# A change to a kernel

A Trainium2 kernel in Tile for eight cores. Each change is traced through the code before it is run; then its result is given, and at the end why.

## The reference

~~~python
import numpy as np
import jax
import jax.numpy as jnp
def _softmax(x, axis=-1):
    return jax.nn.softmax(x, axis=axis)
def _gelu(x):
    return jax.nn.gelu(x, approximate=True)
def _silu(x):
    return jax.nn.silu(x)
def _sigmoid(x):
    return jax.nn.sigmoid(x)
def _layernorm(x, axis=-1, eps=1e-05):
    m = jnp.mean(x, axis=axis, keepdims=True)
    v = jnp.var(x, axis=axis, keepdims=True)
    return (x - m) / jnp.sqrt(v + eps)
def _scatter_add(tgt, idx, src, axis=0):
    return tgt.at[idx].add(src)
def _segment_sum(src, seg, n):
    return jax.ops.segment_sum(src, seg, n)
kernel_name = 'mk_adj_preln_d2_adj_r2_700eb2'
def setup_float32(seed: int=0):
    np.random.seed(seed)
    _w = jnp.asarray
    def _rec_inputs():
        import jax
        import jax.numpy as jnp
        _gk = jax.random.key(0)
        x = -0.001003 + 1 * jax.random.normal(jax.random.fold_in(_gk, 1), (6144, 128), jnp.float32)
        _w = (1.0 + jnp.arange(6144, dtype=jnp.float32)) ** (-0.5)
        _w = _w / _w.mean()
        _pij = jnp.clip(0.000325521 * _w[:, None] * _w[None, :], 0.0, 1.0)
        _a = jax.random.uniform(jax.random.fold_in(_gk, 2), (6144, 6144)) < _pij
        _a = jnp.logical_or(_a, jnp.eye(6144, dtype=bool))
        _af = _a.astype(jnp.float32)
        _af = _af * jax.random.uniform(jax.random.fold_in(_gk, 3), (6144, 6144), jnp.float32, 0.05, 1)
        adj = _af
        return (x, adj)
    x, adj = _rec_inputs()
    def _L0_gnn_setup():
        import jax, jax.numpy as jnp
        import numpy as np
        TAU = 1.0
        EPS = 1e-10
        LN_EPS = 1e-05
        def _layernorm(x, g, b):
            m = jnp.mean(x, axis=-1, keepdims=True)
            v = jnp.mean((x - m) ** 2, axis=-1, keepdims=True)
            return (x - m) * jax.lax.rsqrt(v + LN_EPS) * g + b
        key = jax.random.key(0)
        N, D = (6144, 128)
        ks = jax.random.split(key, 12)
        s = 1.0 / np.sqrt(D)
        inp = {'x': jax.random.normal(ks[0], (N, D), jnp.float32), 'adj': jax.random.uniform(ks[1], (N, N), jnp.float32), 'u': jax.random.uniform(ks[2], (N, 2), jnp.float32), 'W1': jax.random.normal(ks[3], (D, D), jnp.float32) * s, 'b1': jnp.zeros((D,), jnp.float32), 'W2': jax.random.normal(ks[4], (D, D), jnp.float32) * s, 'b2': jnp.zeros((D,), jnp.float32), 'Wg': jax.random.normal(ks[5], (2 * D, D), jnp.float32) * s, 'bg': jnp.zeros((D,), jnp.float32), 'Wn': jax.random.normal(ks[6], (D, 2), jnp.float32) * s, 'bn': jnp.zeros((2,), jnp.float32), 'g_in': jnp.ones((D,), jnp.float32), 'b_in': jnp.zeros((D,), jnp.float32), 'g_out': jnp.ones((D,), jnp.float32), 'b_out': jnp.zeros((D,), jnp.float32)}
        return inp
    _L0_gnn_all = _L0_gnn_setup()
    _L0_gnn_in = {k: v for k, v in _L0_gnn_all.items() if k in ('u', 'W1', 'b1', 'W2', 'b2', 'Wg', 'bg', 'Wn', 'bn', 'g_in', 'b_in', 'g_out', 'b_out')}
    del _L0_gnn_all
    def _L1_gnn_setup():
        import jax, jax.numpy as jnp
        import numpy as np
        N, DIN, DOUT = (4096, 128, 128)
        NEG = -9000000000000000.0
        ALPHA = 0.2
        key = jax.random.key(0)
        kx, ka, kw, ks, kr = jax.random.split(key, 5)
        X = jax.random.normal(kx, (N, DIN), dtype=jnp.float32)
        A = (jax.random.uniform(ka, (N, N)) < 0.01).astype(jnp.float32)
        A = A.at[jnp.arange(N), jnp.arange(N)].set(1.0)
        lim_w = float(np.sqrt(6.0 / (DIN + DOUT)))
        W = jax.random.uniform(kw, (DOUT, DIN), jnp.float32, -lim_w, lim_w)
        b = jnp.zeros((DOUT,), jnp.float32)
        lim_a = float(np.sqrt(6.0 / (DOUT + 1)))
        a_s = jax.random.uniform(ks, (DOUT, 1), jnp.float32, -lim_a, lim_a)
        a_r = jax.random.uniform(kr, (DOUT, 1), jnp.float32, -lim_a, lim_a)
        return {'X': X, 'A': A, 'W': W, 'b': b, 'a_s': a_s, 'a_r': a_r}
    _L1_gnn_all = _L1_gnn_setup()
    _L1_gnn_in = {k: v for k, v in _L1_gnn_all.items() if k in ('W', 'b', 'a_s', 'a_r')}
    del _L1_gnn_all
    return {'x': x, 'adj': adj, 'L0_gnn_u': _L0_gnn_in['u'], 'L0_gnn_W1': _L0_gnn_in['W1'], 'L0_gnn_b1': _L0_gnn_in['b1'], 'L0_gnn_W2': _L0_gnn_in['W2'], 'L0_gnn_b2': _L0_gnn_in['b2'], 'L0_gnn_Wg': _L0_gnn_in['Wg'], 'L0_gnn_bg': _L0_gnn_in['bg'], 'L0_gnn_Wn': _L0_gnn_in['Wn'], 'L0_gnn_bn': _L0_gnn_in['bn'], 'L0_gnn_g_in': _L0_gnn_in['g_in'], 'L0_gnn_b_in': _L0_gnn_in['b_in'], 'L0_gnn_g_out': _L0_gnn_in['g_out'], 'L0_gnn_b_out': _L0_gnn_in['b_out'], 'L1_gnn_W': _L1_gnn_in['W'], 'L1_gnn_b': _L1_gnn_in['b'], 'L1_gnn_a_s': _L1_gnn_in['a_s'], 'L1_gnn_a_r': _L1_gnn_in['a_r']}
def reference_float32(x, adj, L0_gnn_u, L0_gnn_W1, L0_gnn_b1, L0_gnn_W2, L0_gnn_b2, L0_gnn_Wg, L0_gnn_bg, L0_gnn_Wn, L0_gnn_bn, L0_gnn_g_in, L0_gnn_b_in, L0_gnn_g_out, L0_gnn_b_out, L1_gnn_W, L1_gnn_b, L1_gnn_a_s, L1_gnn_a_r):
    import jax
    import jax.numpy as jnp
    def _L0_gnn_ref(x, adj, u, W1, b1, W2, b2, Wg, bg, Wn, bn, g_in, b_in, g_out, b_out):
        import jax, jax.numpy as jnp
        import numpy as np
        TAU = 1.0
        EPS = 1e-10
        LN_EPS = 1e-05
        def _layernorm(x, g, b):
            m = jnp.mean(x, axis=-1, keepdims=True)
            v = jnp.mean((x - m) ** 2, axis=-1, keepdims=True)
            return (x - m) * jax.lax.rsqrt(v + LN_EPS) * g + b
        residual = x
        x_norm = _layernorm(x, g_in, b_in)
        logits = x_norm @ Wn + bn
        gumbel = -jnp.log(-jnp.log(jnp.clip(u, EPS, 1.0)) + EPS)
        y_soft = jax.nn.softmax((logits + gumbel) / TAU, axis=-1)
        hard = jax.nn.one_hot(jnp.argmax(y_soft, axis=-1), 2, dtype=y_soft.dtype)
        y = hard + y_soft - jax.lax.stop_gradient(y_soft)
        gate = y[:, 1]
        sel_adj = adj * gate[:, None] * gate[None, :]
        view1 = x_norm
        view2 = sel_adj @ x_norm
        fusion_gate = jax.nn.sigmoid(jnp.concatenate([view1, view2], axis=-1) @ Wg + bg)
        fused = fusion_gate * (view1 @ W1 + b1) + (1.0 - fusion_gate) * (view2 @ W2 + b2)
        return _layernorm(fused + residual, g_out, b_out)
    def _L1_gnn_ref(X, A, W, b, a_s, a_r):
        import jax, jax.numpy as jnp
        import numpy as np
        N, DIN, DOUT = (4096, 128, 128)
        NEG = -9000000000000000.0
        ALPHA = 0.2
        H = X @ W.T + b
        s = H @ a_s
        r = H @ a_r
        e = jax.nn.leaky_relu(A * s + A * r.T, negative_slope=ALPHA)
        masked = jnp.where(A > 0, e, NEG)
        att = jax.nn.softmax(masked, axis=1)
        H_out = att @ H
        return H_out
    h = jnp.maximum(_layernorm(x, axis=-1), 0.0)
    x = x + _L0_gnn_ref(h, adj, L0_gnn_u, L0_gnn_W1, L0_gnn_b1, L0_gnn_W2, L0_gnn_b2, L0_gnn_Wg, L0_gnn_bg, L0_gnn_Wn, L0_gnn_bn, L0_gnn_g_in, L0_gnn_b_in, L0_gnn_g_out, L0_gnn_b_out)
    h = jnp.maximum(_layernorm(x, axis=-1), 0.0)
    x = x + _L1_gnn_ref(h, adj, L1_gnn_W, L1_gnn_b, L1_gnn_a_s, L1_gnn_a_r)
    return x
_drawn_inputs = setup_float32
def setup_float32(seed=0):
    import zlib
    import numpy as np
    out = dict(_drawn_inputs(seed))
    spreads = {'L0_gnn_b1': (0.0, 0.1),
     'L0_gnn_b2': (0.0, 0.1),
     'L0_gnn_bg': (0.0, 0.508),
     'L0_gnn_bn': (0.0, 0.1),
     'L0_gnn_g_in': (1.0, 0.2),
     'L0_gnn_b_in': (0.0, 0.1),
     'L0_gnn_g_out': (1.0, 0.2),
     'L0_gnn_b_out': (0.0, 0.1),
     'L1_gnn_b': (0.0, 0.1)}
    factors = {}
    for name, (base, spread) in spreads.items():
        noise = np.random.default_rng([zlib.crc32(name.encode()), seed]).standard_normal(out[name].shape)
        drawn = base * np.exp(spread * noise) if base else spread * noise
        out[name] = jnp.asarray(drawn.astype(out[name].dtype))
    for name, factor in factors.items():
        out[name] = (out[name] * factor).astype(out[name].dtype)
    return out
def setup_inputs():
    return {k: jnp.asarray(v).astype(jnp.bfloat16) for k, v in setup_float32(0).items()}
def reference(**inputs):
    out = reference_float32(**{k: v.astype(jnp.float32) for k, v in inputs.items()})
    return jax.tree.map(lambda v: v.astype(jnp.bfloat16), out)
~~~

## The kernel

This version passes the check below.

~~~python
import heapq
from concourse import mybir
import concourse.bass as bass
A = mybir.AluOpType
F = mybir.ActivationFunctionType
BF = mybir.dt.bfloat16
F32 = mybir.dt.float32
R8 = ("core_a", "core_b", "hbm")
NT = 6
NJ = 48
HW = 132
NA = 4
def input_shard_spec():
    return {"adj": (R8, None), "x": (R8, None), "L0_gnn_u": (R8, None)}
def row(ap):
    return ap.rearrange("(o d) -> o d", o=1)
def col(ap):
    return ap.rearrange("(d o) -> d o", o=1)
def kernel(tc, ins, outs):
    nc = tc.nc
    V, S, T, G, SP = nc.vector, nc.scalar, nc.tensor, nc.gpsimd, nc.sync
    adj, out = ins["adj"], outs[0]
    groups = [list(range(8))]
    with tc.sbuf_pool(name="const", bufs=1) as cp, tc.sbuf_pool(name="big", bufs=1) as big, \
            tc.sbuf_pool(name="ep", bufs=2) as ep, tc.sbuf_pool(name="l1", bufs=3) as l1:
        def kt(shape, dt, name):
            return cp.tile(shape, dt, name=name)
        AT = big.tile([128, NT, NJ, 128], BF, name="AT")
        NM = big.tile([128, NT, NJ, 128], BF, name="NM")
        zall = big.tile([128, 8 * NT * 128], BF, name="zall")
        zv = zall[:].rearrange("p (r t d) -> p r t d", r=8, t=NT)
        hall = [big.tile([128, 8, NA, HW], BF, name="hallA"), big.tile([128, 8, NT - NA, HW], BF, name="hallB")]
        hmine = kt([128, NT, HW], BF, "hmine")
        zmine = kt([128, NT, 128], BF, "zmine")
        scr = NM[:, 2:4, :, :].rearrange("p a j q -> p (a j q)")
        pos = [0]
        def sc(dims, dt):
            n = 1
            for d in dims:
                n *= d
            w = n * (2 if dt == F32 else 1)
            ap = scr[:, pos[0]:pos[0] + w]
            pos[0] += w
            assert pos[0] <= 2 * NJ * 128
            if dt == F32:
                ap = ap.bitcast(F32)
            if len(dims) == 2:
                ap = ap.rearrange("p (a b) -> p a b", a=dims[0])
            return ap
        xb = sc([NT, 128], BF)
        ub = kt([128, NT, 2], BF, "ub")
        gin = sc([128], BF)
        bin_ = sc([128], BF)
        wnb = sc([128, 2], BF)
        bnr = kt([128, 2], BF, "bnr")
        SP.dma_start(out=xb, in_=ins["x"][:, :].rearrange("(t p) d -> p t d", p=128))
        SP.dma_start(out=ub[:], in_=ins["L0_gnn_u"][:, :].rearrange("(t p) d -> p t d", p=128))
        SP.dma_start(out=wnb, in_=ins["L0_gnn_Wn"][:, :].partition_broadcast(128))
        SP.dma_start(out=gin, in_=ins["L0_gnn_g_in"][:].partition_broadcast(128))
        SP.dma_start(out=bin_, in_=ins["L0_gnn_b_in"][:].partition_broadcast(128))
        SP.dma_start(out=bnr[:], in_=ins["L0_gnn_bn"][:].partition_broadcast(128))
        w1 = sc([128], BF)
        SP.dma_start(out=w1, in_=ins["L0_gnn_W1"][:, :])
        an = [NM[:, 4, :, :], NM[:, 5, :, :]]
        SP.dma_start(out=an[0], in_=adj[0:128, :].rearrange("p (j q) -> p j q", q=128))
        w2 = sc([128], BF)
        wg = sc([2, 128], BF)
        wl = sc([128], BF)
        asr = kt([128, 2], BF, "asr")
        bl1 = kt([128, 1], BF, "bl1")
        brow = kt([1, 4, 128], BF, "brow")
        gout = kt([128, 128], BF, "gout")
        bout = sc([128], BF)
        for k, nm in enumerate(("L0_gnn_b1", "L0_gnn_bg", "L0_gnn_b2", "L1_gnn_b")):
            SP.dma_start(out=brow[:, k, :], in_=row(ins[nm][:]))
        SP.dma_start(out=w2, in_=ins["L0_gnn_W2"][:, :])
        SP.dma_start(out=wg, in_=ins["L0_gnn_Wg"][:, :].rearrange("(k p) d -> p k d", p=128))
        SP.dma_start(out=wl, in_=ins["L1_gnn_W"][:, :])
        SP.dma_start(out=an[1], in_=adj[128:256, :].rearrange("p (j q) -> p j q", q=128))
        SP.dma_start(out=asr[:, 0:1], in_=ins["L1_gnn_a_r"][:, :])
        SP.dma_start(out=asr[:, 1:2], in_=ins["L1_gnn_a_s"][:, :])
        SP.dma_start(out=bl1[:], in_=col(ins["L1_gnn_b"][:]))
        SP.dma_start(out=gout[:], in_=ins["L0_gnn_g_out"][:].partition_broadcast(128))
        SP.dma_start(out=bout, in_=ins["L0_gnn_b_out"][:].partition_broadcast(128))
        ident = kt([128, 128], BF, "ident")
        ones = kt([128, 128], BF, "ones")
        mhalf = kt([128, NT], F32, "mhalf")
        zrow = kt([1, 400], BF, "zrow")
        G.memset(mhalf[:], -0.5)
        G.memset(ident[:], 0.0)
        G.affine_select(out=ident[:], in_=ident[:], compare_op=A.not_equal, fill=1.0, base=0,
                        pattern=[[-1, 128]], channel_multiplier=1)
        G.memset(ones[:], 1.0)
        G.memset(zrow[:], 0.0)
        G.memset(hmine[:, :, 131:132], 0.0)
        pv_ = tc.psum_pool(name="pv", bufs=2)
        pv = pv_.__enter__()
        pe_ = tc.psum_pool(name="pe", bufs=2)
        pe = pe_.__enter__()
        ph_ = tc.psum_pool(name="ph", bufs=2)
        ph = ph_.__enter__()
        def rstd(dst, var_ap, n):
            V.tensor_scalar(out=dst, in0=var_ap, scalar1=1e-5, scalar2=None, op0=A.add)
            return G.tensor_tensor(out=dst, in0=dst, in1=mhalf[:, 0:n], op=A.pow)
        def stats(src, n, st, mv, rs):
            for t in range(n):
                V.bn_stats(out=st[:, t, :], in_=src[:, t, :])
            for t in range(n):
                V.bn_aggr(out=mv[:, t, :], in_=st[:, t, :])
            return rstd(rs, mv[:, 0:n, 1], n)
        def warm(n, pw=None):
            pw = pw or pe.tile([128, 384], F32, name="pq")
            for k in range(n):
                T.matmul(pw[:], lhsT=ones[:], rhs=ones[:, None, :].to_broadcast([128, 3, 128]), start=True, stop=True)
            return pw
        pw = warm(32)
        wk = lambda n, shape: kt([128] + shape, F32, n)
        uc = wk("uc", [NT, 2])
        gd = wk("gd", [NT])
        cb = wk("cb", [4])
        st1, mv1, rs1, nm1 = wk("st1", [NT, 6]), wk("mv1", [NT, 2]), wk("rs1", [NT]), wk("nm1", [NT])
        st2, mv2, rs2 = wk("st2", [NT, 6]), wk("mv2", [NT, 2]), wk("rs2", [NT])
        dot, gate = wk("dot", [NT]), wk("gate", [NT])
        gateb = kt([128, NT], BF, "gateb")
        h = sc([NT, 128], F32)
        hb = kt([128, NT, 128], BF, "hb")
        xn = sc([NT, 128], BF)
        wd = sc([128], F32)
        wdg = sc([128], F32)
        junk = sc([128], F32)
        V.tensor_scalar(out=uc[:], in0=ub[:], scalar1=1e-10, scalar2=1.0, op0=A.max, op1=A.min)
        S.activation(out=uc[:], in_=uc[:], func=F.Ln)
        V.tensor_scalar(out=uc[:], in0=uc[:], scalar1=-1.0, scalar2=1e-10, op0=A.mult, op1=A.add)
        S.activation(out=uc[:], in_=uc[:], func=F.Ln)
        hv = [slice(0, 3), slice(3, 6)]
        for s_ in hv:
            stats(xb[:, s_, :], 3, st1[:, s_, :], mv1[:, s_, :], rs1[:, s_])
        V.tensor_tensor(out=wd, in0=wnb[:, :, 1], in1=wnb[:, :, 0], op=A.subtract)
        V.scalar_tensor_tensor(out=wdg, in0=wd, scalar=1.0, in1=gin, op0=A.mult, op1=A.mult, accum_out=cb[:, 0:1])
        V.scalar_tensor_tensor(out=junk, in0=wd, scalar=1.0, in1=bin_, op0=A.mult, op1=A.mult, accum_out=cb[:, 1:2])
        for s_ in hv:
            V.scalar_tensor_tensor(out=nm1[:, s_], in0=mv1[:, s_, 0], scalar=-1.0, in1=rs1[:, s_], op0=A.mult, op1=A.mult)
            for t in range(s_.start, s_.stop):
                S.activation(out=h[:, t, :], in_=xb[:, t, :], func=F.Relu, scale=rs1[:, t:t + 1], bias=nm1[:, t:t + 1])
        V.tensor_tensor(out=gd[:], in0=uc[:, :, 1], in1=uc[:, :, 0], op=A.subtract)
        V.tensor_tensor(out=cb[:, 2:3], in0=bnr[:, 0:1], in1=bnr[:, 1:2], op=A.subtract)
        V.tensor_tensor(out=cb[:, 2:3], in0=cb[:, 2:3], in1=cb[:, 1:2], op=A.subtract)
        V.tensor_scalar(out=gd[:], in0=gd[:], scalar1=cb[:, 2:3], scalar2=None, op0=A.add)
        V.tensor_scalar(out=cb[:, 3:4], in0=cb[:, 0:1], scalar1=-1.0, scalar2=None, op0=A.mult)
        for s_ in hv:
            hold = stats(h[:, s_, :], 3, st2[:, s_, :], mv2[:, s_, :], rs2[:, s_])
            for t in range(s_.start, s_.stop):
                V.scalar_tensor_tensor(out=junk, in0=h[:, t, :], scalar=1.0, in1=wdg, op0=A.mult, op1=A.mult,
                                       accum_out=dot[:, t:t + 1])
            V.scalar_tensor_tensor(out=dot[:, s_], in0=mv2[:, s_, 0], scalar=cb[:, 3:4], in1=dot[:, s_],
                                   op0=A.mult, op1=A.add)
        for s_ in hv:
            V.tensor_tensor(out=dot[:, s_], in0=dot[:, s_], in1=rs2[:, s_], op=A.mult)
            V.tensor_tensor(out=gate[:, s_], in0=dot[:, s_], in1=gd[:, s_], op=A.is_gt)
            for t in range(s_.start, s_.stop):
                V.tensor_scalar(out=xn[:, t, :], in0=h[:, t, :], scalar1=mv2[:, t, 0:1], scalar2=rs2[:, t:t + 1],
                                op0=A.subtract, op1=A.mult)
            V.tensor_tensor(out=xn[:, s_, :], in0=xn[:, s_, :], in1=gin[:, None, :].to_broadcast([128, 3, 128]), op=A.mult)
            V.tensor_tensor(out=xn[:, s_, :], in0=xn[:, s_, :], in1=bin_[:, None, :].to_broadcast([128, 3, 128]), op=A.add)
            for t in range(s_.start, s_.stop):
                V.tensor_scalar(out=zmine[:, t, :], in0=xn[:, t, :], scalar1=gate[:, t:t + 1], scalar2=None, op0=A.mult)
        tc.hold_ready_signals(groups, hold.ins)
        with tc.collective(replica_groups=groups, shared_outs=[zall[:]], sems=1) as cc:
            inc = cc.remote_dma_broadcast_einops(zv, zmine[:], remote_sem=cc.sems[0],
                                                 repeat="R p t d -> S p R t d")
            cc.wait_inc(cc.sems[0], inc, acquire=[zall[:]])
        for it in range(2, NT):
            SP.dma_start_transpose(out=AT[:, it, :, :], in_=adj[it * 128:(it + 1) * 128, :])
        rhs1 = kt([128, 3, 128], BF, "rhs1")
        rhs2 = kt([128, 3, 128], BF, "rhs2")
        rb = kt([1, 3, 128], BF, "rb")
        wcat = kt([128, 130], BF, "wcat")
        wsb = kt([128, 128], BF, "wsb")
        bcat = kt([1, 130], BF, "bcat")
        sb0 = kt([128, 1], F32, "sb0")
        xnT = kt([128, NT, 128], BF, "xnT")
        gbc = kt([128, NT, 128], BF, "gbc")
        x1 = kt([128, NT, 128], F32, "x1")
        for k, c1, c2 in ((0, 0.5, -0.5), (2, 0.5, 0.5)):
            S.activation(out=rhs1[:, k, :], in_=w1, func=F.Copy, scale=c1)
            S.activation(out=rhs2[:, k, :], in_=w2, func=F.Copy, scale=c2)
        S.copy(out=rhs1[:, 1, :], in_=wg[:, 0, :])
        S.copy(out=rhs2[:, 1, :], in_=wg[:, 1, :])
        G.tensor_tensor(out=x1[:], in0=xb, in1=bout[:, None, :].to_broadcast([128, NT, 128]), op=A.add)
        G.tensor_tensor(out=rb[:, 0, :], in0=brow[:, 0, :], in1=brow[:, 2, :], op=A.subtract)
        G.tensor_scalar(out=rb[:, 0, :], in0=rb[:, 0, :], scalar1=0.5, scalar2=None, op0=A.mult)
        G.tensor_copy(out=rb[:, 1, :], in_=brow[:, 1, :])
        G.tensor_tensor(out=rb[:, 2, :], in0=brow[:, 0, :], in1=brow[:, 2, :], op=A.add)
        G.tensor_scalar(out=rb[:, 2, :], in0=rb[:, 2, :], scalar1=0.5, scalar2=None, op0=A.mult)
        G.memset(wcat[:, 128:129], 0.0)
        G.memset(bcat[:, 128:129], 1.0)
        G.tensor_copy(out=bcat[:, 0:128], in_=brow[:, 3, :])
        S.copy(out=hb[:], in_=h)
        V.tensor_copy(out=gateb[:], in_=gate[:])
        with tc.psum_pool(name="ptr", bufs=2) as ptr:
            def nat(it):
                for b in range(6):
                    pt = ptr.tile([128, 8, 128], BF, name="ptr")
                    for k in range(8):
                        T.transpose(pt[:, k, :], an[it][:, b * 8 + k, :], ident[:])
                    warm(2, pw)
                    if it == 0 or b % 2:
                        S.copy(out=AT[:, it, b * 8:b * 8 + 8, :], in_=pt[:])
                    else:
                        V.tensor_copy(out=AT[:, it, b * 8:b * 8 + 8, :], in_=pt[:])
            nat(0)
            pt = ptr.tile([128, 8, 128], BF, name="ptr")
            for t in range(NT):
                T.transpose(pt[:, t, :], xn[:, t, :], ident[:])
            T.transpose(pt[:, 6, :], wl, ident[:])
            V.tensor_copy(out=xnT[:], in_=pt[:, 0:NT, :])
            V.tensor_copy(out=wcat[:, 0:128], in_=pt[:, 6, :])
            nat(1)
            for half in range(2):
                pg = pe.tile([128, 384], F32, name="pq")
                for t in range(3):
                    T.matmul(pg[:, t * 128:(t + 1) * 128], lhsT=gateb[:, 3 * half + t:3 * half + t + 1].to_broadcast([128, 128]),
                             rhs=ident[:], start=True, stop=True)
                S.copy(out=gbc[:, 3 * half:3 * half + 3, :], in_=pg[:])
            pa = pe.tile([128, 384], F32, name="pq")
            T.matmul(pa[:, 0:2], lhsT=wl, rhs=asr[:], start=True, stop=True)
            T.matmul(pa[:, 2:3], lhsT=bl1[:].to_broadcast([128, 128]), rhs=asr[:, 1:2], start=True, stop=True)
            T.matmul(pa[0:1, 4:5], lhsT=bl1[:], rhs=asr[:, 0:1], start=True, stop=True)
            S.copy(out=wcat[:, 129:130], in_=pa[:, 0:1])
            S.copy(out=wsb[:], in_=pa[:, 1:2].to_broadcast([128, 128]))
            S.copy(out=sb0[:], in_=pa[:, 2:3])
            S.copy(out=bcat[:, 129:130], in_=pa[0:1, 4:5])
        pacc_ = tc.psum_pool(name="pacc", bufs=1)
        pacc = pacc_.__enter__()
        sbc = kt([128, NT, 128], BF, "sbc")
        s025 = kt([128, NT, 128], BF, "s025")
        stf, mvf, rsf = wk("stf", [NT, 6]), wk("mvf", [NT, 2]), wk("rsf", [NT])
        stg, mvg, rsg = wk("stg", [NT, 6]), wk("mvg", [NT, 2]), wk("rsg", [NT])
        def negmask(it):
            for q in range(6):
                js = slice(8 * q, 8 * q + 8)
                V.tensor_scalar(out=NM[:, it, js, :], in0=AT[:, it, js, :], scalar1=0.0, scalar2=-1.0, op0=A.is_gt, op1=A.add)
                yield 0.55
        def layer0(t):
            v2 = pv.tile([128, 128], F32, name="v2")
            pq = pe.tile([128, 384], F32, name="pq")
            T.matmul(pq[:], lhsT=ones[0:1, :], rhs=rb[:], start=True, stop=False)
            T.matmul(pq[:, 256:384], lhsT=ident[:], rhs=hb[:, t, :], start=False, stop=False)
            T.matmul(pq[:], lhsT=xnT[:, t, :], rhs=rhs1[:], start=False, stop=False)
            for j in range(NJ):
                T.matmul(v2[:], lhsT=zv[:, j // NT, j % NT, :], rhs=AT[:, t, j, :], start=(j == 0), stop=(j == NJ - 1))
                if j % 8 == 7:
                    yield 0.53
            v2b = ep.tile([128, 128], BF, name="v2b")
            th = ep.tile([128, 128], F32, name="th")
            f = ep.tile([128, 128], F32, name="f")
            y = ep.tile([128, 128], F32, name="y")
            h1 = ep.tile([128, 128], BF, name="h1")
            h1T = ep.tile([128, 128], BF, name="h1T")
            V.tensor_tensor(out=v2b[:], in0=v2[:], in1=gbc[:, t, :], op=A.mult)
            yield 0.35
            T.matmul(pq[:], lhsT=v2b[:], rhs=rhs2[:], start=False, stop=True)
            yield 0.4
            S.activation(out=th[:], in_=pq[:, 128:256], func=F.Tanh, scale=0.5)
            yield 0.35
            V.tensor_tensor(out=f[:], in0=th[:], in1=pq[:, 0:128], op=A.mult)
            yield 0.33
            V.tensor_tensor(out=f[:], in0=f[:], in1=pq[:, 256:384], op=A.add)
            yield 0.33
            V.bn_stats(out=stf[:, t, :], in_=f[:])
            yield 0.33
            V.bn_aggr(out=mvf[:, t, :], in_=stf[:, t, :])
            yield 0.2
            rstd(rsf[:, t:t + 1], mvf[:, t:t + 1, 1], 1)
            V.scalar_tensor_tensor(out=y[:], in0=f[:], scalar=mvf[:, t, 0:1], in1=gout[:], op0=A.subtract, op1=A.mult)
            yield 0.85
            V.scalar_tensor_tensor(out=x1[:, t, :], in0=y[:], scalar=rsf[:, t:t + 1], in1=x1[:, t, :], op0=A.mult, op1=A.add)
            yield 0.33
            V.bn_stats(out=stg[:, t, :], in_=x1[:, t, :])
            yield 0.33
            V.bn_aggr(out=mvg[:, t, :], in_=stg[:, t, :])
            yield 0.2
            pows.append(rstd(rsg[:, t:t + 1], mvg[:, t:t + 1, 1], 1))
            yield 0.85
            V.tensor_scalar(out=h1[:], in0=x1[:, t, :], scalar1=mvg[:, t, 0:1], scalar2=rsg[:, t:t + 1], op0=A.subtract, op1=A.mult)
            yield 0.4
            p = ph.tile([128, 512], F32, name="ph")
            hT = p[:, 448:512].bitcast(BF)
            T.transpose(hT, h1[:], ident[:])
            yield 0.3
            V.tensor_scalar(out=h1T[:], in0=hT, scalar1=0.0, scalar2=None, op0=A.max)
            yield 0.3
            T.matmul(p[:, 0:130], lhsT=ones[0:1, :], rhs=bcat[:], start=True, stop=False)
            T.matmul(p[:, 0:130], lhsT=h1T[:], rhs=wcat[:], start=False, stop=True)
            T.matmul(p[:, 256:384], lhsT=wsb[:], rhs=h1T[:], start=True, stop=True)
            yield 0.5
            S.copy(out=hmine[:, t, 0:130], in_=p[:, 0:130])
            S.activation(out=sbc[:, t, :], in_=p[:, 256:384], func=F.Identity, bias=sb0[:])
            yield 0.35
            V.tensor_tensor(out=hmine[:, t, 130:131], in0=p[:, 129:130], in1=hmine[:, t, 129:130], op=A.subtract)
            yield 0.25
            V.tensor_scalar(out=s025[:, t, :], in0=sbc[:, t, :], scalar1=0.25, scalar2=None, op0=A.mult)
        pows = []
        def exchange(dst, src):
            with tc.collective(replica_groups=groups, shared_outs=[dst], sems=1) as cc:
                inc = cc.remote_dma_broadcast_einops(dst, src, remote_sem=cc.sems[0], repeat="R p t d -> S p R t d")
                cc.wait_inc(cc.sems[0], inc, acquire=[dst])
        rneg = [kt([128, 8, NA], F32, "rnegA"), kt([128, 8, NT - NA], F32, "rnegB")]
        rpos = [kt([128, 8, NA], F32, "rposA"), kt([128, 8, NT - NA], F32, "rposB")]
        def rvec(g):
            V.tensor_tensor(out=rpos[g][:], in0=hall[g][:, :, :, 129], in1=hall[g][:, :, :, 130], op=A.add)
            V.tensor_scalar(out=rneg[g][:], in0=rpos[g][:], scalar1=-1.0, scalar2=None, op0=A.mult)
            V.tensor_scalar(out=rpos[g][:], in0=rpos[g][:], scalar1=1.25, scalar2=None, op0=A.mult)
        acc = [pacc.tile([128, 3, 129], F32, name="acc%d" % g) for g in range(2)]
        for g in range(2):
            T.matmul(acc[g][:], lhsT=zrow[:, 0:128], rhs=zrow[:, 0:387], start=True, stop=False, skip_group_check=True)
        class Chunk:
            def __init__(self, n, jts, i0, ni, pc):
                self.jts, self.i0, self.ni, self.w, self.pc, self.nj = jts, i0, ni, ni * 128, pc, len(jts)
                self.m = zall[:, (n % 6) * 1024:(n % 6) * 1024 + 1024]
                self.sl = slice(i0, i0 + ni)
                self.m4 = self.m.rearrange("p (b a q) -> p b a q", a=ni, b=self.nj)
                self.m3 = self.m.rearrange("p (b c) -> p b c", b=self.nj)
            def jcol(self, k):
                g, r, t = self.jts[k]
                return r * NT + NA * g + t
            def scores(self):
                for k, (g, r, t) in enumerate(self.jts):
                    V.tensor_scalar(out=self.m4[:, k], in0=sbc[:, self.sl, :], scalar1=rneg[g][:, r, t:t + 1],
                                    scalar2=rpos[g][:, r, t:t + 1], op0=A.max, op1=A.add)
            def add(self):
                sv = s025[:, self.sl, :].rearrange("p a q -> p (a q)")
                for eng, lo, hi in ((G, 0, self.pc), (V, self.pc, self.w)):
                    eng.tensor_tensor(out=self.m3[:, :, lo:hi], in0=self.m3[:, :, lo:hi],
                                      in1=sv[:, None, lo:hi].to_broadcast([128, self.nj, hi - lo]), op=A.add)
            def mult(self):
                k = 0
                while k < self.nj:
                    e = k + 1
                    while e < self.nj and self.jcol(e) == self.jcol(e - 1) + 1:
                        e += 1
                    j0 = self.jcol(k)
                    V.tensor_tensor(out=self.m4[:, k:e], in0=self.m4[:, k:e],
                                    in1=AT[:, self.sl, j0:j0 + e - k, :].rearrange("p a b q -> p b a q"), op=A.mult)
                    k = e
            def expo(self):
                self.p = l1.tile([128, 1024], BF, name="p", bufs=4)
                S.activation(out=self.p[:], in_=self.m, func=F.Exp, scale=0.8)
            def pe(self, last):
                p4 = self.p[:].rearrange("p (b a q) -> p b a q", a=self.ni, b=self.nj)
                for k, (g, r, t0) in enumerate(self.jts):
                    rhs = hall[g][:, r, t0, 0:129]
                    for a in range(self.ni):
                        t = self.i0 + a
                        T.matmul(acc[t // 3][:, t % 3, :], lhsT=NM[:, t, self.jcol(k), :], rhs=rhs, start=False,
                                 stop=False, skip_group_check=True)
                        T.matmul(acc[t // 3][:, t % 3, :], lhsT=p4[:, k, a, :], rhs=rhs, start=False,
                                 stop=last and k == self.nj - 1, skip_group_check=True)
        omine = zmine
        rd = wk("rd", [NT])
        def finish(i0, ni):
            for t in range(i0, i0 + ni):
                V.reciprocal(out=rd[:, t:t + 1], in_=acc[t // 3][:, t % 3, 128:129])
                V.scalar_tensor_tensor(out=omine[:, t, :], in0=acc[t // 3][:, t % 3, 0:128], scalar=rd[:, t:t + 1],
                                       in1=x1[:, t, :], op0=A.mult, op1=A.add)
        def send(i0, ni, dst):
            ov = dst.rearrange("p (r t d) -> p r t d", r=8, t=ni)
            exchange(ov, omine[:, i0:i0 + ni, :])
            orow = out[:, :].rearrange("(r t p) d -> p r t d", r=8, p=128)
            for t in range(ni):
                SP.dma_start(out=orow[:, :, i0 + t, :], in_=ov[:, :, t, :])
        specs = [([(0, r, t0), (0, r, t0 + 1)], 0, NA, 352) for r in range(8) for t0 in (0, 2)]
        specs += [([(1, r, 0), (1, r, 1)], 0, NA, 352) for r in range(8)]
        n1 = len(specs)
        specs += [([(0, r, t) for t in range(4)], NA, 2, 216) for r in range(8)]
        specs += [([(1, r + e, t) for e in range(2) for t in range(2)], NA, 2, 216) for r in range(0, 8, 2)]
        n2 = len(specs)
        LAG = 2
        heap = []
        def at(time, gen):
            heapq.heappush(heap, (time, len(heap) + order[0], gen))
            order[0] += 100
        order = [0]
        def once(fn, *args):
            def g():
                fn(*args)
                return
                yield
            return g()
        def exchange_a():
            exchange(hall[0][:], hmine[:, 0:NA, :])
        chunks = []
        def attention():
            for s_ in range(n2 + LAG):
                if s_ < n2:
                    chunks.append(Chunk(s_, *specs[s_]))
                    chunks[s_].scores()
                    yield 0.4
                    chunks[s_].add()
                    yield 0.3
                c_ = s_ - LAG
                if c_ >= 0:
                    chunks[c_].mult()
                    yield 0.3
                    chunks[c_].expo()
                    chunks[c_].pe(c_ in (n1 - 1, n2 - 1))
                    yield 0.5
                if c_ == n1 + 1:
                    finish(0, NA)
                if c_ == n1 + 3:
                    send(0, NA, NM[:, 0, 0:8 * NA, :].rearrange("p a b -> p (a b)"))
            finish(NA, 2)
            send(NA, 2, NM[:, 1, 0:8 * 2, :].rearrange("p a b -> p (a b)"))
        def warming(n, k):
            pw = pe.tile([128, 384], F32, name="pq")
            for _ in range(n):
                warm(k, pw)
                yield 0.5
        def slow(gen, skip, factor):
            for k, dt in enumerate(gen):
                yield dt if k < skip else dt * factor
        for t, start in enumerate((30.5, 33.7, 37.3, 43.4, 48.9, 54.5)):
            at(start, slow(layer0(t), 6, (1.3, 1.12, 1.12, 1.0, 1.12, 1.9)[t]))
        for t, start, f in ((0, 25.5, 1.0), (1, 30.5, 1.0), (2, 37.5, 1.6), (3, 43.4, 1.0), (4, 54.0, 1.0), (5, 58.0, 1.3)):
            at(start, slow(negmask(t), 0, f))
        for start, n, k in ((41.2, 3, 3), (47.2, 3, 3), (52.6, 3, 3), (57.8, 9, 3)):
            at(start, warming(n, k))
        at(54.0, once(exchange_a))
        at(58.5, once(rvec, 0))
        at(58.6, attention())
        at(72.0, once(exchange, hall[1][:], hmine[:, NA:NT, :]))
        at(80.0, once(rvec, 1))
        with tc.manual_schedule():
            while heap:
                time, o, gen = heapq.heappop(heap)
                try:
                    dt = next(gen)
                    heapq.heappush(heap, (time + dt, o, gen))
                except StopIteration:
                    pass
        for c in (pacc_, ph_, pe_, pv_):
            c.__exit__(None, None, None)
~~~

## The check

Each version is built for the chip and then run in the instruction-level simulator with its race detector on. The run must end, and the outputs must be finite and agree with the reference within bounds. A version can fail by a data race, a semaphore race, a deadlock, NaN or inf, wrong values, a read of memory that it has not written, or a refusal by the build. The simulator fills memory that was never written with NaN and refuses most reads of bytes that still belong to an earlier tile. Tile gives a tile its slot at its first write; tiles of one tag take their slots in the order in which the code first writes them, while other ready work may be reordered; a deadlock over slots is found when the kernel is built. The race detector takes semaphore waits and drains, with what follows from them, as order. Queue order serves between TensorE's matmuls and transposes, except in the row-tile case below; on another engine it does not order a compute instruction's write after an earlier compute instruction's read, whatever the distance. It also counts as data races, when nothing orders them, two engines on one PSUM bank and 32-partition quadrant, reads included; two matmuls from different row tiles of one tiling mode into one bank and quadrant; and two Pool instructions in which different Q7 cores both read or both write the same 16 partitions, the cores being counted from each operand's start partition. A wait on an engine's compute instruction covers its earlier compute instructions. Most reads of SBUF or PSUM bytes last written under another tensor's name are refused, padding included.

## Change 1, to the kernel above

~~~diff
--- before.py
+++ after.py
@@ -93,12 +93,14 @@
         G.memset(ones[:], 1.0)
         G.memset(zrow[:], 0.0)
         G.memset(hmine[:, :, 131:132], 0.0)
-        pv_ = tc.psum_pool(name="pv", bufs=2)
+        pv_ = tc.psum_pool(name="pv", bufs=1)
         pv = pv_.__enter__()
         pe_ = tc.psum_pool(name="pe", bufs=2)
         pe = pe_.__enter__()
-        ph_ = tc.psum_pool(name="ph", bufs=2)
+        ph_ = tc.psum_pool(name="ph", bufs=1)
         ph = ph_.__enter__()
+        pn_ = tc.psum_pool(name="pn", bufs=1)
+        pn = pn_.__enter__()
         def rstd(dst, var_ap, n):
             V.tensor_scalar(out=dst, in0=var_ap, scalar1=1e-5, scalar2=None, op0=A.add)
             return G.tensor_tensor(out=dst, in0=dst, in1=mhalf[:, 0:n], op=A.pow)
@@ -169,7 +171,7 @@
             inc = cc.remote_dma_broadcast_einops(zv, zmine[:], remote_sem=cc.sems[0],
                                                  repeat="R p t d -> S p R t d")
             cc.wait_inc(cc.sems[0], inc, acquire=[zall[:]])
-        for it in range(2, NT):
+        for it in range(2, NT - 1):
             SP.dma_start_transpose(out=AT[:, it, :, :], in_=adj[it * 128:(it + 1) * 128, :])
         rhs1 = kt([128, 3, 128], BF, "rhs1")
         rhs2 = kt([128, 3, 128], BF, "rhs2")
@@ -182,10 +184,10 @@
         gbc = kt([128, NT, 128], BF, "gbc")
         x1 = kt([128, NT, 128], F32, "x1")
         for k, c1, c2 in ((0, 0.5, -0.5), (2, 0.5, 0.5)):
-            S.activation(out=rhs1[:, k, :], in_=w1, func=F.Copy, scale=c1)
-            S.activation(out=rhs2[:, k, :], in_=w2, func=F.Copy, scale=c2)
-        S.copy(out=rhs1[:, 1, :], in_=wg[:, 0, :])
-        S.copy(out=rhs2[:, 1, :], in_=wg[:, 1, :])
+            G.tensor_scalar(out=rhs1[:, k, :], in0=w1, scalar1=c1, scalar2=None, op0=A.mult)
+            G.tensor_scalar(out=rhs2[:, k, :], in0=w2, scalar1=c2, scalar2=None, op0=A.mult)
+        G.tensor_copy(out=rhs1[:, 1, :], in_=wg[:, 0, :])
+        G.tensor_copy(out=rhs2[:, 1, :], in_=wg[:, 1, :])
         G.tensor_tensor(out=x1[:], in0=xb, in1=bout[:, None, :].to_broadcast([128, NT, 128]), op=A.add)
         G.tensor_tensor(out=rb[:, 0, :], in0=brow[:, 0, :], in1=brow[:, 2, :], op=A.subtract)
         G.tensor_scalar(out=rb[:, 0, :], in0=rb[:, 0, :], scalar1=0.5, scalar2=None, op0=A.mult)
@@ -203,8 +205,7 @@
                     pt = ptr.tile([128, 8, 128], BF, name="ptr")
                     for k in range(8):
                         T.transpose(pt[:, k, :], an[it][:, b * 8 + k, :], ident[:])
-                    warm(2, pw)
-                    if it == 0 or b % 2:
+                    if it == 0 and b < 4 or b % 2:
                         S.copy(out=AT[:, it, b * 8:b * 8 + 8, :], in_=pt[:])
                     else:
                         V.tensor_copy(out=AT[:, it, b * 8:b * 8 + 8, :], in_=pt[:])
@@ -216,6 +217,7 @@
             V.tensor_copy(out=xnT[:], in_=pt[:, 0:NT, :])
             V.tensor_copy(out=wcat[:, 0:128], in_=pt[:, 6, :])
             nat(1)
+            SP.dma_start(out=an[1], in_=adj[640:768, :].rearrange("p (j q) -> p j q", q=128))
             for half in range(2):
                 pg = pe.tile([128, 384], F32, name="pq")
                 for t in range(3):
@@ -241,14 +243,33 @@
                 js = slice(8 * q, 8 * q + 8)
                 V.tensor_scalar(out=NM[:, it, js, :], in0=AT[:, it, js, :], scalar1=0.0, scalar2=-1.0, op0=A.is_gt, op1=A.add)
                 yield 0.55
+        vt = pv.tile([128, 4, 128], F32, name="vt")
+        pt5 = pn.tile([128, 2, 4, 128], BF, name="pt5")
+        pneg = pn.tile([128, 128], F32, name="pneg")
+        n_det = 3 * NJ
+        det = [0]
+        def nat5():
+            for b in range(12):
+                for k in range(4):
+                    T.transpose(pt5[:, b % 2, k, :], an[1][:, b * 4 + k, :], ident[:])
+                S.copy(out=AT[:, 5, b * 4:b * 4 + 4, :], in_=pt5[:, b % 2])
+                yield 0.5
+        def detect(pieces, n=8):
+            for _ in range(pieces):
+                for _ in range(n):
+                    k = det[0]
+                    det[0] += 1
+                    T.matmul(pneg[:], lhsT=NM[:, k // NJ, k % NJ, :], rhs=AT[:, k // NJ, k % NJ, :], start=(k == 0),
+                             stop=(k == n_det - 1))
+                yield 0.53
         def layer0(t):
-            v2 = pv.tile([128, 128], F32, name="v2")
+            v2 = vt[:, t % 2, :]
             pq = pe.tile([128, 384], F32, name="pq")
             T.matmul(pq[:], lhsT=ones[0:1, :], rhs=rb[:], start=True, stop=False)
             T.matmul(pq[:, 256:384], lhsT=ident[:], rhs=hb[:, t, :], start=False, stop=False)
             T.matmul(pq[:], lhsT=xnT[:, t, :], rhs=rhs1[:], start=False, stop=False)
             for j in range(NJ):
-                T.matmul(v2[:], lhsT=zv[:, j // NT, j % NT, :], rhs=AT[:, t, j, :], start=(j == 0), stop=(j == NJ - 1))
+                T.matmul(v2, lhsT=zv[:, j // NT, j % NT, :], rhs=AT[:, t, j, :], start=(j == 0), stop=(j == NJ - 1))
                 if j % 8 == 7:
                     yield 0.53
             v2b = ep.tile([128, 128], BF, name="v2b")
@@ -257,7 +278,7 @@
             y = ep.tile([128, 128], F32, name="y")
             h1 = ep.tile([128, 128], BF, name="h1")
             h1T = ep.tile([128, 128], BF, name="h1T")
-            V.tensor_tensor(out=v2b[:], in0=v2[:], in1=gbc[:, t, :], op=A.mult)
+            V.tensor_tensor(out=v2b[:], in0=v2, in1=gbc[:, t, :], op=A.mult)
             yield 0.35
             T.matmul(pq[:], lhsT=v2b[:], rhs=rhs2[:], start=False, stop=True)
             yield 0.4
@@ -300,6 +321,8 @@
             V.tensor_tensor(out=hmine[:, t, 130:131], in0=p[:, 129:130], in1=hmine[:, t, 129:130], op=A.subtract)
             yield 0.25
             V.tensor_scalar(out=s025[:, t, :], in0=sbc[:, t, :], scalar1=0.25, scalar2=None, op0=A.mult)
+            done.append(t)
+        done = []
         pows = []
         def exchange(dst, src):
             with tc.collective(replica_groups=groups, shared_outs=[dst], sems=1) as cc:
@@ -356,19 +379,83 @@
                                  stop=False, skip_group_check=True)
                         T.matmul(acc[t // 3][:, t % 3, :], lhsT=p4[:, k, a, :], rhs=rhs, start=False,
                                  stop=last and k == self.nj - 1, skip_group_check=True)
-        omine = zmine
-        rd = wk("rd", [NT])
-        def finish(i0, ni):
-            for t in range(i0, i0 + ni):
+        om = lambda t: zmine[:, t, :] if t < NA else hmine[:, t, 0:128]
+        rd, okd = wk("rd", [NT]), wk("okd", [NT])
+        negs = wk("negs", [40])
+        bad = wk("bad", [4])
+        D_LO, D_HI = 0.04, 1e30
+        def finish(ts):
+            for t in ts:
                 V.reciprocal(out=rd[:, t:t + 1], in_=acc[t // 3][:, t % 3, 128:129])
-                V.scalar_tensor_tensor(out=omine[:, t, :], in0=acc[t // 3][:, t % 3, 0:128], scalar=rd[:, t:t + 1],
+                V.scalar_tensor_tensor(out=om(t), in0=acc[t // 3][:, t % 3, 0:128], scalar=rd[:, t:t + 1],
                                        in1=x1[:, t, :], op0=A.mult, op1=A.add)
-        def send(i0, ni, dst):
-            ov = dst.rearrange("p (r t d) -> p r t d", r=8, t=ni)
-            exchange(ov, omine[:, i0:i0 + ni, :])
+        def check_rows(t0, t1):
+            for a, b in ((t0, min(t1, 3)), (max(t0, 3), t1)):
+                if a < b:
+                    D = acc[a // 3][:, a % 3:a % 3 + b - a, 128]
+                    V.tensor_scalar(out=okd[:, a:b], in0=D, scalar1=D_HI, scalar2=None, op0=A.is_le)
+                    V.scalar_tensor_tensor(out=okd[:, a:b], in0=D, scalar=D_LO, in1=okd[:, a:b], op0=A.is_ge, op1=A.mult)
+        def send(g):
+            i0, ni, w, src = ((0, NA, 128, zmine[:, 0:NA, :]), (NA, NT - NA, HW, hmine[:, NA:NT, :]))[g]
+            ov = NM[:, g, :, :].rearrange("p a b -> p (a b)")[:, 0:8 * ni * w].rearrange("p (r t d) -> p r t d", r=8, t=ni)
+            exchange(ov, src)
             orow = out[:, :].rearrange("(r t p) d -> p r t d", r=8, p=128)
             for t in range(ni):
-                SP.dma_start(out=orow[:, :, i0 + t, :], in_=ov[:, :, t, :])
+                SP.dma_start(out=orow[:, :, i0 + t, :], in_=ov[:, :, t, 0:128])
+            return ov
+        def negscan(k):
+            t, j = 3 + k // 12, (k % 12) * 4
+            S.activation(out=vt[:], in_=AT[:, t, j:j + 4, :], func=F.Relu, scale=-1.0, accum_out=negs[:, k:k + 1])
+        def neg_flag():
+            V.scalar_tensor_tensor(out=vt[:, 0, :], in0=pneg[:], scalar=1.0, in1=ident[:], op0=A.mult, op1=A.mult,
+                                   accum_out=negs[:, 36:37])
+            V.tensor_reduce(out=bad[:, 0:1], in_=negs[:, 0:37], axis=mybir.AxisListType.X, op=A.add)
+            V.tensor_scalar(out=bad[:, 0:1], in0=bad[:, 0:1], scalar1=0.0, scalar2=None, op0=A.is_gt)
+            V.tensor_scalar(out=bad[:, 0:1], in0=bad[:, 0:1], scalar1=-1.0, scalar2=None, op0=A.mult)
+        def row_flag():
+            V.tensor_reduce(out=bad[:, 1:2], in_=okd[:], axis=mybir.AxisListType.X, op=A.add)
+            V.tensor_scalar(out=hmine[:, NA:NT, 128], in0=bad[:, 1:2].to_broadcast([128, 2]), scalar1=bad[:, 0:1],
+                            scalar2=float(NT), op0=A.add, op1=A.not_equal)
+        def fallback():
+            flat = lambda ap: ap.rearrange("p a j q -> p (a j q)")
+            X = flat(NM[:, 2:4]).bitcast(F32).rearrange("p (j q) -> p j q", q=128)
+            tmp = flat(NM[:, 4:5]).bitcast(F32)
+            U = tmp[:, 0:1024].rearrange("p (j q) -> p j q", q=128)
+            M1 = tmp[:, 1024:2048].rearrange("p (j q) -> p j q", q=128)
+            rall = tmp[:, 2048:2096]
+            mx = tmp[:, 2112:2240]
+            mrow = tmp[:, 2240:2241]
+            mxb = tmp[:, 2304:2368].bitcast(BF)
+            dg = tmp[:, 2368:2432].bitcast(BF)
+            pb = NM[:, 5]
+            rv = rall.rearrange("p (r t) -> p r t", t=NT)
+            for g, sl in ((0, slice(0, NA)), (1, slice(NA, NT))):
+                V.tensor_scalar(out=rv[:, :, sl], in0=rneg[g][:], scalar1=-1.0, scalar2=None, op0=A.mult)
+            pm, pT = fps[:, 0:128], fps[:, 256:320].bitcast(BF)
+            for t in range(NT):
+                for q in range(6):
+                    js = slice(8 * q, 8 * q + 8)
+                    V.tensor_tensor(out=U, in0=sbc[:, t, None, :].to_broadcast([128, 8, 128]),
+                                    in1=rall[:, js, None].to_broadcast([128, 8, 128]), op=A.add)
+                    V.scalar_tensor_tensor(out=U, in0=U, scalar=0.2, in1=U, op0=A.mult, op1=A.max)
+                    V.tensor_tensor(out=U, in0=U, in1=AT[:, t, js, :], op=A.mult)
+                    V.tensor_scalar(out=M1, in0=AT[:, t, js, :], scalar1=0.0, scalar2=-1.0, op0=A.is_gt, op1=A.add)
+                    V.scalar_tensor_tensor(out=U, in0=M1, scalar=1.0, in1=U, op0=A.add, op1=A.mult)
+                    V.scalar_tensor_tensor(out=X[:, js, :], in0=M1, scalar=9e15, in1=U, op0=A.mult, op1=A.add)
+                V.tensor_reduce(out=mx, in_=X.rearrange("p j q -> p q j"), axis=mybir.AxisListType.X, op=A.max)
+                V.tensor_copy(out=mxb, in_=mx)
+                T.transpose(pT, mxb, ident[:])
+                V.tensor_reduce(out=mrow, in_=pT, axis=mybir.AxisListType.X, op=A.max)
+                V.tensor_scalar(out=dg, in0=ident[:], scalar1=mrow, scalar2=None, op0=A.mult)
+                T.matmul(pm, lhsT=ones[:], rhs=dg, start=True, stop=True)
+                V.tensor_tensor(out=X, in0=X, in1=pm[:, None, :].to_broadcast([128, NJ, 128]), op=A.subtract)
+                S.activation(out=pb, in_=X, func=F.Exp)
+                for j in range(NJ):
+                    r, tt = j // NT, j % NT
+                    rhs = hall[0][:, r, tt, 0:129] if tt < NA else hall[1][:, r, tt - NA, 0:129]
+                    T.matmul(acc[t // 3][:, t % 3, :], lhsT=pb[:, j, :], rhs=rhs, start=(j == 0), stop=(j == NJ - 1),
+                             skip_group_check=True)
+                finish([t])
         specs = [([(0, r, t0), (0, r, t0 + 1)], 0, NA, 352) for r in range(8) for t0 in (0, 2)]
         specs += [([(1, r, 0), (1, r, 1)], 0, NA, 352) for r in range(8)]
         n1 = len(specs)
@@ -381,14 +468,6 @@
             heapq.heappush(heap, (time, len(heap) + order[0], gen))
             order[0] += 100
         order = [0]
-        def once(fn, *args):
-            def g():
-                fn(*args)
-                return
-                yield
-            return g()
-        def exchange_a():
-            exchange(hall[0][:], hmine[:, 0:NA, :])
         chunks = []
         def attention():
             for s_ in range(n2 + LAG):
@@ -403,33 +482,38 @@
                     chunks[c_].mult()
                     yield 0.3
                     chunks[c_].expo()
+                    negscan(c_)
                     chunks[c_].pe(c_ in (n1 - 1, n2 - 1))
                     yield 0.5
                 if c_ == n1 + 1:
-                    finish(0, NA)
-                if c_ == n1 + 3:
-                    send(0, NA, NM[:, 0, 0:8 * NA, :].rearrange("p a b -> p (a b)"))
-            finish(NA, 2)
-            send(NA, 2, NM[:, 1, 0:8 * 2, :].rearrange("p a b -> p (a b)"))
-        def warming(n, k):
-            pw = pe.tile([128, 384], F32, name="pq")
-            for _ in range(n):
-                warm(k, pw)
-                yield 0.5
+                    finish(range(0, NA))
+                    check_rows(0, NA)
+                if c_ == n1 + 4:
+                    send(0)
+            neg_flag()
+            finish(range(NA, NT))
+            check_rows(NA, NT)
+            row_flag()
         def slow(gen, skip, factor):
             for k, dt in enumerate(gen):
                 yield dt if k < skip else dt * factor
-        for t, start in enumerate((30.5, 33.7, 37.3, 43.4, 48.9, 54.5)):
-            at(start, slow(layer0(t), 6, (1.3, 1.12, 1.12, 1.0, 1.12, 1.9)[t]))
-        for t, start, f in ((0, 25.5, 1.0), (1, 30.5, 1.0), (2, 37.5, 1.6), (3, 43.4, 1.0), (4, 54.0, 1.0), (5, 58.0, 1.3)):
+        for t, start, f in ((0, 30.0, 1.0), (1, 33.3, 1.0), (2, 36.7, 1.0), (3, 42.0, 1.0), (4, 47.5, 1.0), (5, 56.0, 1.3)):
+            at(start, slow(layer0(t), 6, f))
+        for t, start, f in ((0, 31.0, 1.0), (1, 36.5, 1.0), (2, 41.0, 1.0), (3, 46.5, 1.0), (4, 66.0, 4.0), (5, 80.0, 4.0)):
             at(start, slow(negmask(t), 0, f))
-        for start, n, k in ((41.2, 3, 3), (47.2, 3, 3), (52.6, 3, 3), (57.8, 9, 3)):
-            at(start, warming(n, k))
-        at(54.0, once(exchange_a))
-        at(58.5, once(rvec, 0))
-        at(58.6, attention())
-        at(72.0, once(exchange, hall[1][:], hmine[:, NA:NT, :]))
-        at(80.0, once(rvec, 1))
+        for start, n in ((40.2, 3), (45.3, 4), (50.9, 3)):
+            at(start, detect(n))
+        at(60.0, slow(detect(16, 4), 0, 3.2))
+        at(52.8, nat5())
+        def exch(g):
+            while len(done) < (NA, NT)[g]:
+                yield 0.1
+            exchange(hall[g][:], hmine[:, (0, NA)[g]:(NA, NT)[g], :])
+            yield (3.4, 9.0)[g]
+            rvec(g)
+        at(50.0, exch(0))
+        at(56.5, attention())
+        at(60.0, exch(1))
         with tc.manual_schedule():
             while heap:
                 time, o, gen = heapq.heappop(heap)
@@ -438,5 +522,19 @@
                     heapq.heappush(heap, (time + dt, o, gen))
                 except StopIteration:
                     pass
-        for c in (pacc_, ph_, pe_, pv_):
+            assert det[0] == n_det, det
+            ovb = send(1)
+            fps = ph.tile([128, 512], F32, name="ph")
+            flg = kt([128, 8], BF, "flg")
+            flag = kt([1, 1], mybir.dt.int32, "flag")
+            V.tensor_copy(out=flg[:], in_=ovb[:, :, 0, 128])
+            T.matmul(fps[0:1, 400:408], lhsT=ones[:, 0:1], rhs=flg[:], start=True, stop=True)
+            V.tensor_reduce(out=bad[0:1, 2:3], in_=fps[0:1, 400:408], axis=mybir.AxisListType.X, op=A.max)
+            V.tensor_scalar(out=flag[:], in0=bad[0:1, 2:3], scalar1=0.0, scalar2=None, op0=A.is_gt)
+        redo = nc.values_load(flag[0:1, 0:1], min_val=0, max_val=1)
+        with tc.If(redo > 0):
+            fallback()
+            send(0)
+            send(1)
+        for c in (pacc_, pn_, ph_, pe_, pv_):
             c.__exit__(None, None, None)
~~~

### Trace

1. The hunks, in order.
 - PSUM pools: pv goes 2→1, ph goes 2→1, and a new pn holds tags pt5 and pneg.
 - DMA transposes now cover `it` 2..4 only.
 - The scaling of rhs1/rhs2 moves from ScalarE to GpSimd.
 - `nat` loses `warm(2, pw)` and its copy engines change.
 - an[1] is reloaded with adj rows 640:768.
 - New: vt, pt5, pneg, nat5, detect. v2 becomes `vt[:, t % 2, :]`.
 - `done.append(t)` is added at the end of layer0.
 - `om` puts outputs 4 and 5 in hmine. check_rows, negscan, neg_flag, row_flag and fallback are new. send(1) carries 132 columns.
 - attention calls negscan, and all start times are new.
 - After the loop come send(1), the flag, values_load, and an If with the fallback.

2. PSUM banks. vt is 4·128·4 = 2048 bytes, one bank. pe has two, ph one, pt5 (2·4·128·2 = 2048 bytes) one, pneg one: six. The ptr pool adds two for eight, and after its exit pacc adds two for eight. The space fits exactly.

3. SBUF. AT and NM take 73728 bytes each, zall 12288, hall 12672, together 172416. The const pool is near 20 KiB, ep 4608, l1 8192. The total is about 205 thousand bytes against about 212992, and the growth (okd, negs, bad, flg, flag) is a few hundred bytes. It fits.

4. GpSimd operands. `G.tensor_scalar(out=rhs1[:, k, :], in0=w1, ...)` and the copies touch only SBUF. w1, w2 and wg lie in `scr`, which is NM[:, 2:4]. negmask(2), traced at 41.0, overwrites them later under the same tile, so Tile makes it wait. Closed.

5. nat5 against layer0(5). Piece b of nat5 is traced at 52.8 + 0.5b and fills j 4b..4b+3. Piece i of layer0(5) is traced at 56.0 + 0.53i and needs b up to 2i+1. For i=0, b=1 is at 53.3. For i=4, b=9 is at 57.3 against 58.12. For i=5, b=11 is at 58.3 against 58.65. Every write precedes its read. The two halves of pt5 share a bank between TensorE and ScalarE, but they are one tile, and Tile orders same-bank pairs within a tensor.

6. detect. Pieces are 3·8 + 4·8 + 3·8 + 16·4 = 144 = 3·NJ, as the assert demands. k runs through NM tiles 0, 1, 2; negmask(2) ends near 44.3 and k=96 comes after 60. pneg has its own bank and a single start at k=0. The diagonal sums -AT where AT ≤ 0, which is zero for this adj.

7. Accumulation in vt. Do two v2 groups overlap in one bank, with one start clearing the other's bits? Each group takes six pieces. Group 0 has pieces from 30.0 to 32.65, group 1 from 33.3 to 35.95, group 2 from 36.7, then 42.0, 47.5 and 56.0. All matmuls of a group are issued before the next start, and the Trainium skill has matmuls complete in program order. `start=True` clears only bits and leaves the data of the other column block. The V read of group 0 at 33.18 shares the bank with group 1's writes, but within one tile, which Tile serializes.

8. Another user of vt is negscan: `S.activation(out=vt[:], in_=AT[:, t, j:j + 4, :], func=F.Relu, scale=-1.0, ...)`. It writes all four blocks, so both v2 slots. Is layer0 finished with v2 by the first call? attention starts at 56.5. Trip s_=0: scores 56.5, add 56.9, next trip 57.2. Trip s_=1: scores 57.2, add 57.6, next 57.9. Trip s_=2: scores 57.9, add 58.3, mult 58.6, then expo and `negscan(c_)` with c_=0 at 58.9.

9. layer0(5) at `(5, 56.0, 1.3)`: its pieces run at 56.0, 56.53, 57.06, 57.59, 58.12, 58.65. `slow(..., 6, f)` leaves the first six delays unscaled, so the generator resumes at 59.18, and there it runs `V.tensor_tensor(out=v2b[:], in0=v2, in1=gbc[:, t, :], op=A.mult)`. In program order: last matmul into vt[:, 1] at 58.65, ScalarE write of vt[:] at 58.9, VectorE read of vt[:, 1] at 59.18.

10. Is there anything that shifts either time? The heap pops by time alone. exch polls in its own generator and does not delay the others. The first exchange waits on four entries in `done`: layer0(3) ends at 42.0 + 3.18 + 6.95 = 52.13, and rvec(0) is near 55.6, before 56.5. attention has no gate. The order of step 9 stands. vt is one tile allocated once, so there is no slot release to detain negscan. Tile derives dependencies from the traced order: the activation waits for the matmuls, and the V read waits for the activation. That is properly ordered, so no race is seen; the read gets relu(-AT[:, 3, 0:4]), which is zero for non-negative adj.

11. Consequence: v2b for row tile 5 is all zeros on each core. view2 is lost from `T.matmul(pq[:], lhsT=v2b[:], rhs=rhs2[:])`, both in the fusion gate and in the W2 term. The self-loop plus neighbours give view2 a sizeable value on rows with gate 1, so about half of one tile in six changes, through the W2 term of `fused`, ahead of the last layer norm. The values stay finite. Its h1 also feeds hall[1] and every row's attention.

12. Remaining places. rvec(1): layer0(5) ends near 68.2, rvec near 77.3, and chunk 16's scores are at 56.5 + 1.4 + 21 = 78.9, so in order. negmask(5) has its last piece at 91, and chunk 24's matmuls come at 94.9. For ph with one slot, uses last about 1.5 and starts are over 3 apart, so no slot cycle. negs columns 0..36 and all six okd are written before their reduces. send(1) has 8·2·132 = 2112 elements, within NM[:, 1], and hmine columns 128..131 are written.

13. Flag: okd sums to 6, bad[0] is 0, and `not_equal` 6 gives 0, so the fallback is most likely not taken. If it did run, it would recompute only attention and would reuse the wrong x1. Whether a collective inside `tc.If` builds is not printed.

14. The fault that occurs on every schedule is step 9's overwrite of v2 for t=5 before its evacuation. Correct ordering hides it from the race detector, and zeros are finite. Forecast: the run ends with wrong values in row tile 5 of each core.

Verdict before the run: it gives wrong values (chance of passing: 13 in 100).

### Result

The version gave wrong values.

~~~text
AssertionError: relative error 8.433738e-02 > 2e-2
assert 0.08433737922171969 < 0.02
~~~

## Trying a fix

Steps 8 to 11 found it: `negscan(0)`, traced at 58.9, writes all of `vt`; `layer0(5)` reads `vt[:, 1]` only at 59.18. Tile's ordering preserves the loss, so tile 5's zero `v2b` is the likely source of 8.433738e-02 against 2e-2. Scans must follow all six evacuations; holding them back needs no extra memory.

~~~diff
--- before.py
+++ after.py
@@ -280,4 +280,5 @@
             h1T = ep.tile([128, 128], BF, name="h1T")
             V.tensor_tensor(out=v2b[:], in0=v2, in1=gbc[:, t, :], op=A.mult)
+            evac.append(t)
             yield 0.35
             T.matmul(pq[:], lhsT=v2b[:], rhs=rhs2[:], start=False, stop=True)
@@ -324,4 +325,5 @@
             done.append(t)
         done = []
+        evac, scans = [], []
         pows = []
         def exchange(dst, src):
@@ -483,5 +485,7 @@
                     yield 0.3
                     chunks[c_].expo()
-                    negscan(c_)
+                    scans.append(c_)
+                    while len(evac) == NT and scans:
+                        negscan(scans.pop(0))
                     chunks[c_].pe(c_ in (n1 - 1, n2 - 1))
                     yield 0.5
~~~

At 58.9 `evac` holds five entries, so scan 0 waits; at 60.4 it holds six, and scans 0 and 1 run after the read of 59.18. All 36 scan columns are still written before `neg_flag`. No tile or semaphore is added. Chunks 0 to 2 overwrite `zall` only after the matching matmul pieces of `layer0(5)`. The remaining risk is a second numerical or race fault behind the wrong values, such as in the flag path. Chance of passing: 88 in 100.

The patched version passed the check.

The pass confirms that scans held until `evac` has six entries leave the tile-5 sum intact; the patched version was not run on a chip. The patch cures the fault: program order now puts every scan after all six evacuations, and the scans stay. Given up is only scan 0's place at 58.9; it moves to 60.4. The pass does not prove the `fallback()` arm.

## Why change 1 failed

Tile takes dependencies from traced order within a tile, as its rules and the code have it: a write traced before the last read of a live value is ordered before that read, and no race remains to report. Before the change each `v2` was its own tile from `pv` with two slots, and nothing else wrote it. A later user would have had to wait for its slot to be released.

A chip would be harmed too, though that was not run: the synchronised program itself overwrites the sum before it is read.

The trace in hindsight. The trace's forecast was right. Steps 8 and 9 decided it, and step 10 explained why no race is reported. The recount agrees: 144 = 3·NJ in step 6, 52.13 in step 10, 68.2, 78.9 and 94.9 in step 12. Step 13 left open whether a collective inside `tc.If` builds; the patched version keeps that block and passed, so it does. Its "most likely not taken" stayed an inference, and no run printed shows the branch.

To carry over. When an added instruction uses a PSUM accumulator tile as a throwaway output in a hand-timed schedule, check at each of its traced times that no block it writes holds a sum still being accumulated or still to be read; Tile keeps the traced order even when that order destroys a live value.
